# A change to a kernel

A Trainium2 kernel in raw Bass. Each change is traced through the code before it is run; then its result is given, and at the end why.

## The inputs

From the reference program:

~~~python
kernel_name = 'mk_gnn_resnorm_d4_gnn_r32_5e09a2'
~~~

The reference program's inputs, by name, type and shape:

~~~text
x: float32 [3125, 128]
src: int32 [50000]
dst: int32 [50000]
edge_attr_128: float32 [50000, 128]
L0_gnn_u: float32 [1, 64]
L0_gnn_W1a: float32 [256, 256]
L0_gnn_b1a: float32 [256]
L0_gnn_W1b: float32 [256, 256]
L0_gnn_b1b: float32 [256]
L0_gnn_W2a: float32 [384, 256]
L0_gnn_b2a: float32 [256]
L0_gnn_W2b: float32 [256, 128]
L0_gnn_b2b: float32 [128]
L1_gnn_W1: float32 [128, 128]
L1_gnn_att_src1: float32 [4, 32]
L1_gnn_att_dst1: float32 [4, 32]
L1_gnn_b1: float32 [128]
L1_gnn_W2: float32 [128, 128]
L1_gnn_att_src2: float32 [1, 128]
L1_gnn_att_dst2: float32 [1, 128]
L1_gnn_b2: float32 [128]
L2_gnn_Ws0: float32 [128, 256]
L2_gnn_Wn0: float32 [128, 256]
L2_gnn_b0: float32 [256]
L2_gnn_Ws1: float32 [256, 256]
L2_gnn_Wn1: float32 [256, 256]
L2_gnn_b1: float32 [256]
L2_gnn_Ws2: float32 [256, 128]
L2_gnn_Wn2: float32 [256, 128]
L2_gnn_b2: float32 [128]
L3_gnn_mlp_w: float32 [128, 128]
L3_gnn_mlp_b: float32 [128]
L3_gnn_scale: float32 [128]
~~~

## The kernel

This version passes the check below. Parts that the changes do not touch are left out, as marked.

~~~python
from contextlib import ExitStack
import concourse.bass as bass
from concourse import mybir
F32 = mybir.dt.float32
BF16 = mybir.dt.bfloat16
I32 = mybir.dt.int32
ALU = mybir.AluOpType
ACT = mybir.ActivationFunctionType
AX_X = mybir.AxisListType.X
P = 128
N_NODES, N_EDGES, D = 3125, 50000, 128
NB = -(-N_EDGES // P)
NT = 26
NODES = NT * P
S = NB + NT - 1
G = 4
UNROLL = 4
NG = S // G
CH = 98
NCH = 4
BCH = S // 4
COLS = 416
NCOL = NODES // COLS
PAD_NODE = NODES - 1
RING_GROUPS = {"mlp": 12, "sage0": 13, "sage1": 13, "sage2": 13}
RING_FIRST = {"mlp": 9, "sage0": 0, "sage1": 0, "sage2": 0}
NBG = -(-NB // G)
# ... lines 28 to 32 left out
assert NG % UNROLL == 0 and UNROLL % 2 == 0 and S % (2 * G) == 0 and NCH * CH >= NB and NCOL * COLS == NODES and S <= 512 and NT * P > N_NODES + 1
# ... lines 34 to 40 left out
    at, out = 0, {}
# ... lines 42 to 47 left out
PASSES = ["mlp", "gat1", "gat2", "sage0", "sage1", "sage2", "pool"]
ROW = {"mlp": 256, "gat1": D + HEADS, "gat2": D + 1, "sage0": 128, "sage1": 256, "sage2": 128, "pool": 128}
SUMS = {"mlp": 2 * P + 1, "gat1": D + 2 * HEADS, "gat2": D + 2, "sage0": P, "sage1": 2 * P, "sage2": P, "pool": 2 * D}
# ... lines 51 to 68 left out
def fills_read(upto, who):
    return sum(f[2] == who for f in FILLS[:upto])
def packs(per):
    return [list(range(a, min(a + per, NT))) for a in range(0, NT, per)]
SAGE = ["sage0", "sage1", "sage2"]
SQUARED = ["mlp", "gat1", "gat2", "sage0", "sage1", "sage2", "pool"]
SUMMED_ON_DVE = ["mlp", "gat1", "gat2", "sage1", "pool"]
def ring_counts():
    out, had = {}, [0] * max(RING_GROUPS.values())
    for k, n in RING_GROUPS.items():
        for j in range(NBG):
            had[j % n] += 16 * min(G, NB - j * G)
            out[k, j] = had[j % n]
    return out
RING_COUNT = ring_counts()
def program(nc, edges_i, src_blocks, ea_blocks, ea_rows, x_rows, xT_in, wpack, rpack, out):
    with ExitStack() as ctx:
        def sb(name, shape, dt=F32):
            return ctx.enter_context(nc.sbuf_tensor(name, shape, dt))
        def sem(name):
            return ctx.enter_context(nc.semaphore(name))
        table = {k: nc.dram_tensor(f"table_{k}", (NODES, ROW[k]), F32, kind="Internal").ap() for k in PASSES}
# ... lines 91 to 96 stand in the diff
        big = sb("big", [P, 6, NODES])
        x_sb = sb("x_sb", [P, NT, D])
        xT = sb("xT", [P, NODES])
        h_sb = sb("h_sb", [P, NT, D + 2 * HEADS])
        y_sb = sb("y_sb", [P, NT, D])
        w_sb = sb("w_sb", [P, W_COLS])
        r_sb = sb("r_sb", [P, R_COLS])
        ident = sb("ident", [P, P])
        ones = sb("ones", [P, P])
        iota_i = sb("iota_i", [P, S], I32)
        iota = sb("iota", [P, S])
        part_i = sb("part_i", [P, 1], I32)
# ... lines 109 to 116 stand in the diff
        neg_one = sb("neg_one", [P, 1])
        src_block = sb("src_block", [P, NB], I32)
        zeros = sb("zeros", [1, 512])
        adst = sb("adst", [P, NT, 3 * HEADS], BF16)
        Wc = sb("Wc", [P, 2, 256])
        bc = sb("bc", [3, 256], BF16)
        bc_left = sb("bc_left", [3, 2, 256])
        gcat = {"gat1": sb("gcat1", [P, D + 2 * HEADS]), "gat2": sb("gcat2", [P, D + 2])}
        att_block = sb("att_block", [P, 2 * HEADS])
        head_mask = sb("head_mask", [P, HEADS])
        small = sb("small", [P, 8, NT * HEADS])
        stat = sb("stat", [P, 3, NT])
        inv_row = sb("inv_row", [P, NT])
        chain = sb("chain", [P, 64])
        rows = sb("rows", [P, 2, G, 256])
        onehot = sb("onehot", [P, 2, G, P])
        ea_sb = sb("ea_sb", [P, 2, G, P])
        s_run = sb("s_run", [P, 2, G * P])
        w_run = sb("w_run", [P, 2, G * P])
        flat = big[:, :, :].rearrange("p a n -> p (a n)")
        def part_of_big(at, n):
            return flat[:, at:at + n]
        def groups_in(tile, first=0):
            words = tile.rearrange("p g f -> p (g f)") if len(tile.shape) == 3 else tile
            return [words[:, at:at + G * P].rearrange("p (g e) -> p g e", g=G) for at in range(first, words.shape[1], G * P)]
# ... lines 142 to 150 left out
        lo = 3 * NODES
# ... lines 152 to 155 left out
        assert NT * SUMS["mlp"] <= MLP_RING and MLP_RING + RING_GROUPS["mlp"] * G * ROW["mlp"] <= 6 * NODES
        rel_b = ea_sb[:, :, :, :].rearrange("p b g e -> p (b g e)")[:, 0:512].bitcast(BF16)\
            .rearrange("p (b n) -> p b n", b=2)
        def ring_of_gat(k):
            return part_of_big(GAT_RING_AT, GAT_RING * ROW[k]).rearrange("p (r f) -> p r f", f=ROW[k])
        rel_T = part_of_big(GAT_RING_AT + GAT_RING * ROW["gat1"], 512).bitcast(BF16).rearrange("p (b n) -> p b n", b=2)
        assert GAT_RING_AT + GAT_RING * ROW["gat1"] + 512 <= 6 * NODES
        y_words = y_sb[:, :, :].rearrange("p t f -> p (t f)")
# ... lines 164 to 179 left out
        edges_in = part_of_big(0, 2048).bitcast(I32)
        edges_f = part_of_big(2048, 2048).rearrange("p (k c e) -> p k c e", k=4, c=NCH)
        sel = part_of_big(4096, NCH * S).rearrange("p (c s) -> p c s", c=NCH)
        moved = part_of_big(5760, S)
        tile_f = part_of_big(6176, S)
        block_f = part_of_big(6592, S)
        ends = part_of_big(7008, NT)
        below = part_of_big(7040, NCH * NT).rearrange("p (c t) -> p c t", c=NCH)
        chunk_part = part_of_big(7150, NCH)
        key = part_of_big(7155, 1)
# ... lines 190 to 195 stand in the diff
            at = lo if k == "sage2" else 0
            return part_of_big(at, NT * SUMS[k]).rearrange("p (t f) -> p t f", t=NT)
        spare = big[:, 2, :]
        node_sums = ps[:, 0:7, :].rearrange("p a n -> p (a n)")[:, 0:NODES].rearrange("p (t f) -> p t f", t=NT)
        slot_f = {"mlp": ea_sb[0:1, 0, :, :].rearrange("p g e -> p (g e)")[:, 0:S], "sage": s_run[0:1, 0, 0:S]}
        over = {"mlp": ea_sb[0:1, 1, :, :].rearrange("p g e -> p (g e)")[:, 0:S], "sage": s_run[0:1, 1, 0:S]}
        big_rows = big[:, 3:5, :].rearrange("p a n -> p (a n)").rearrange("p (t f) -> p t f", t=NT)
        y_flat = y_sb[:, :, :].rearrange("p t f -> p (t f)")
        hidden = h_sb[:, :, :].rearrange("p t f -> p (t f)")[:, 0:8 * COLS].rearrange("p (k u n) -> p k u n", k=2, u=4)
        flags = y_sb[0:3, 0:NT // 2, :].rearrange("p t f -> p (t f)").bitcast(BF16)
        bc_sum = small[0:3, 0:3, :].rearrange("p a n -> p (a n)")[:, 0:256]
        def groups_at(at, n):
            return groups_in(part_of_big(at, n * G * P))
        sweep_ea = {"sage0": groups_at(3 * NODES, 2), "sage2": groups_at(4 * NODES, 2)}
# ... lines 210 to 215 stand in the diff
        weighted_edges = part_of_big(2 * NODES, POOL_RING * G * 2 * D).rearrange("p (r f) -> p r f", f=2 * D)
        assert len(pool_ea) == len(pool_below) == POOL_LOADS and POOL_RING == RING_GROUPS["sage0"]
        assert NT * SUMS["pool"] <= 2 * NODES and POOL_RING * G * 2 * D <= 4 * NODES and CH * NCH == NBG * G
        def size_of(j):
            return min(G, NB - j * G)
        def words(buf, j):
            return buf.rearrange("p g e -> p (g e)")[:, 0:size_of(j) * P]
        def blocks_of(blocks, j):
            return blocks[j * G:j * G + size_of(j), :, :].rearrange("b p e -> p b e")
        def bank_groups(bank):
# ... lines 226 to 236 left out
        def over_tiles(row):
            return row.unsqueeze(1).to_broadcast([P, NT, D])
# ... lines 239 to 253 left out
        fill_done, read_by = sem("fill_done"), {"act": sem("read_by_act"), "dve": sem("read_by_dve")}
# ... lines 255 to 280 left out
        ea_loaded = [sem("ea_loaded0"), sem("ea_loaded1")]
        edge_product, pre_ready, parts_ready, elu_ready = (
            sem("edge_product"), sem("pre_ready"), sem("parts_ready"), sem("elu_ready"))
        rel_loaded = [sem("rel_loaded0"), sem("rel_loaded1")]
        squares_ready, term_done, rel_ready = sem("squares_ready"), sem("term_done"), sem("rel_ready")
        batch_gathered = [sem(f"batch_gathered{q}") for q in range(3)]
        masks_loaded = [sem("masks_loaded0"), sem("masks_loaded1")]
        terms_joined, logits_ready, logits_turned = sem("terms_joined"), sem("logits_ready"), sem("logits_turned")
        ends_ready, ends_turned = sem("ends_ready"), sem("ends_turned")
# ... lines 290 to 296 stand in the diff
        pool_gathered = [sem(f"pool_gathered{q}") for q in range(POOL_GATHER)]
        pool_ea_loaded = [sem(f"pool_ea_loaded{q}") for q in range(POOL_LOADS)]
        below_loaded = [sem(f"below_loaded{q}") for q in range(POOL_LOADS)]
        below_turned, edge_terms_ready, values_ready = sem("below_turned"), sem("edge_terms_ready"), sem("values_ready")
        exp_ready, edges_scaled = sem("exp_ready"), sem("edges_scaled")
        def has(g, back=0):
            return not isinstance(g, int) or 0 <= g - back < NG
        def early(x, n):
            return isinstance(x, int) and x < n
# ... lines 306 to 335 left out
        def ring_of(k):
            at = {"mlp": MLP_RING, "sage0": 0, "sage1": 0, "sage2": 2 * NODES}[k]
            return part_of_big(at, RING_GROUPS[k] * G * ROW[k]).rearrange("p (r f) -> p r f", f=ROW[k])
        def sums_before(k):
            return G * NG * sum(p in SUMMED_ON_DVE for p in PASSES[:PASSES.index(k)])
        def own_columns_at(g):
            return g % 6 == 5 and g // 6 < 2 * NCOL
        def own_rows_at(g):
            return g % 12 == 11 and g // 12 < NPACK
        block = ctx.enter_context(nc.Block())
        @block.sync
        def _(sp):
            sp.dma_start(edges_in[0:CH, :], edges_i).then_inc(edges_loaded, 16)
            sp.dma_start(xT[:, :], xT_in).then_inc(x_loaded, 16)
            def write_parts(to, rows_sb, per, ready):
                units = packs(per)
                for i in range(TABLE_PARTS):
                    lo, hi = (-(-len(units) * k // TABLE_PARTS) for k in (i, i + 1))
                    tiles = slice(units[lo][0], units[hi - 1][-1] + 1)
                    sp.wait_ge(*ready(hi - 1))
                    sp.dma_start(to[:, tiles, :], rows_sb[:, tiles, :]).then_inc(table_written, 16)
# ... lines 357 to 364 left out
            def load_ea(g, b, freed, at):
                if not early(g, 2):
                    sp.wait_ge(freed, at + g - 1)
                for j, blk in enumerate(step_values(mybir.EngineType.SP, block_i, g, NB - 1)):
                    sp.dma_start(ea_sb[:, b, j, :], ea_blocks[bass.ds(blk, 1), :, :].rearrange("o p e -> p (o e)"))\
                      .then_inc(ea_loaded[b], 16)
            def load_rows_of(rows_in_dram, to, loaded, g, b):
                sp.dma_start(to[:, b, :],
                             rows_in_dram[bass.ds(g * G, G), :].rearrange("s e -> (s e)").partition_broadcast(P))\
# ... lines 374 to 377 left out
            sp.wait_ge(sel_ready, 1)
            sp.wait_ge(slots_ready, 1)
            slots(sp, lambda g, b: load_ea(g, b, edge_product, 0), 0)
            def attention_rows(k):
                n, heads = GAT[k]
                sp.wait_ge(rows_stored, 192)
                sp.wait_ge(acc_zeroed, PASSES.index(k) + 1)
                for g in range(NG):
                    if g % BATCH == 0:
                        x = g // BATCH
                        if x >= 2:
                            sp.wait_ge(below_max_ready, n * NK + x - 1)
                        for h in range(heads):
                            for m, mask_rows in enumerate((neg_rows, end_rows)):
                                sp.dma_start(masks[h * STEPS:(h + 1) * STEPS, x % 2, m, :],
                                             mask_rows[x * STEPS:(x + 1) * STEPS, :]).then_inc(masks_loaded[x % 2], 16)
                    if g >= 2:
# ... lines 395 to 406 stand in the diff
                          .then_inc(sweep_stored[(j - 1) % 2], 16)
            def store_below():
                for b in range(2):
                    sp.wait_ge(sweep_stored[b], 16 * (NBG // 2))
                for i in range(NBG + 1):
                    j = NBG - 1 - i
                    if i < NBG:
                        if i >= 2:
                            sp.wait_ge(below_done, i - 1)
                        sp.dma_start(prefix["sage2"][i % 2][:, 0:size_of(j), :], blocks_of(prefix_blocks, j))\
# ... lines 417 to 422 stand in the diff
                          .then_inc(sweep_stored[(i - 1) % 2], 16)
            def load_edge_features():
                sp.wait_ge(summed, base["sage2"] + NG)
                for b in range(2):
                    sp.wait_ge(sweep_stored[b], 16 * NBG)
                for j in range(NBG):
                    q = j % POOL_LOADS
                    if j >= POOL_LOADS:
                        sp.wait_ge(below_turned, j - POOL_LOADS + 1)
                    sp.dma_start(pool_below[q][:, 0:size_of(j), :], blocks_of(below_blocks, j)).then_inc(below_loaded[q], 16)
                    if j >= POOL_LOADS:
                        sp.wait_ge(edges_scaled, j - POOL_LOADS + 1)
                    sp.dma_start(pool_ea[q][:, 0:size_of(j), :], blocks_of(ea_rows, j)).then_inc(pool_ea_loaded[q], 16)
# ... lines 436 to 439 left out
            write_table("sage0", x_sb[:, :, :], norms=2)
            store_prefixes()
            write_table("sage1", low, "p1", 2)
            write_table("sage2", h_sb[:, :, 0:D], "p2", 4)
# ... lines 444 to 448 left out
            for u, tiles in enumerate(packs(4)):
                sp.wait_ge(x_ready, 3 * NPACK + u + 1)
                at = slice(tiles[0], min(tiles[-1] + 1, full))
                if at.start < at.stop:
                    sp.dma_start(out_tiles[:, at, :], x_sb[:, at, :]).then_inc(out_written, 16)
            sp.dma_start(out[full * P:N_NODES, :], x_sb[0:N_NODES - full * P, full, :]).then_inc(out_written, 16)
            sp.wait_ge(out_written, 16 * (1 + -(-full // 4)))
        @block.gpsimd
        def _(pool):
# ... lines 458 to 460 left out
            def gather_blocks(k, freed, at, lag):
                ring, n = ring_of(k), RING_GROUPS[k]
                pool.wait_ge(table_written, 16 * TABLE_PARTS * (PASSES.index(k) + 1))
                for j in range(NBG):
# ... lines 465 to 485 left out
            def gather_rows_of_pool():
                pool.wait_ge(table_written, 16 * TABLE_PARTS * (PASSES.index("pool") + 1))
                for j in range(NBG):
# ... lines 489 to 492 left out
                    for i in range(size_of(j)):
# ... lines 494 to 501 left out
            gather_blocks("sage0", summed, base["sage0"], LAG)
            gather_blocks("sage1", summed, base["sage1"], LAG)
            gather_blocks("sage2", summed, base["sage2"], LAG)
            gather_rows_of_pool()
        @block.tensor
        def _(pe):
            pe.wait_ge(below_ready, 1)
            for c in range(NCH):
                mm = pe.matmul(ps[0:NT - 1, 0, 0:1], below[0:CH, c, 0:NT - 1], ones[0:CH, 0:1],
                               start=(c == 0), stop=(c == NCH - 1))
# ... lines 512 to 534 left out
            def column_products(name, terms_of):
                for c in range(NCOL):
# ... lines 537 to 543 left out
            def turn_rows(name, of, ready, before=0):
                for u, tiles in enumerate(packs(4)):
                    bank = fill(name, u)
                    pe.wait_ge(ready, before + u + 1)
                    for i, t in enumerate(tiles):
                        mm = pe.transpose(bank[:, i * P:(i + 1) * P], of(t), ident[:, :])
# ... lines 550 to 555 left out
            for n, k in enumerate((0, 1)):
                for c in range(NCH):
                    mm = pe.matmul(ps[:, 2 + n, 0:S], edges_f[0:CH, k, c, :], sel[0:CH, c, :],
                                   start=(c == 0), stop=(c == NCH - 1))
                mm.then_inc(cols_moved, 1)
            for q in range(4):
                at = slice(q * BCH, (q + 1) * BCH)
                for n, k in enumerate((1, 2, 3)):
                    for c in range(NCH):
                        pe.matmul(ps[0:BCH, 5 + q % 2, n * P:(n + 1) * P], sel[0:CH, c, at], edges_f[0:CH, k, c, :],
                                  start=(c == 0), stop=(c == NCH - 1))
# ... lines 567 to 579 left out
            for k in range(2):
                pe.matmul(bank[0:3, 0:256], weight("b1b", 0, k, 1).to_broadcast([P, 3]), weight("W2a", 1 + k),
                          start=(k == 0), stop=False)
            pe.wait_ge(read_by["dve"], fills_read(FIRST_FILL["Wc"] + 2, "dve"))
            for m in range(2):
                mm = pe.matmul(bank[0:3, 0:256], neg_one[:, :].to_broadcast([P, 3]), Wc[:, m, :], start=False, stop=(m == 1))
# ... lines 586 to 614 left out
            for m in range(2):
                for u, tiles in enumerate(packs(4)):
                    bank = fill("mT", 7 * m + u)
                    pe.wait_ge(mean_ready, u + 1)
                    for i, t in enumerate(tiles):
                        mm = pe.transpose(bank[:, i * P:(i + 1) * P], mean[:, t, m * P:(m + 1) * P], ident[:, :])
                    mm.then_inc(fill_done, 1)
            for u, tiles in enumerate(packs(4)):
                bank = fill("flag", u)
                for i, t in enumerate(tiles):
                    mm = pe.matmul(bank[0:3, i * P:(i + 1) * P], mean[:, t, 2 * P:2 * P + 1].to_broadcast([P, 3]), ident[:, :],
# ... lines 626 to 639 left out
            def attention_pass(k):
# ... lines 641 to 655 left out
                def turn_logits(x):
# ... lines 657 to 659 left out
                    pe.transpose(ps[0:R, 1, 0:P], logits[:, 0:R], ident[:, :]).then_inc(logits_turned, 1)
# ... lines 661 to 678 left out
                def turn_weights(x):
# ... lines 680 to 683 left out
                    for i in range(2):
                        mm = pe.transpose(ps[:, 2 + x % 2, i * R:(i + 1) * R], weights_T[0:R, i, :], ident[0:R, 0:R])
# ... lines 686 to 706 left out
            turn_rows("gT", lambda t: y_sb[:, t, :], g1_ready)
# ... lines 708 to 712 left out
            def clear_sums():
                for bank in range(7):
                    n = min(512, NODES - bank * 512)
                    pe.matmul(ps[:, bank, 0:n], ones[0:1, :], zeros[0:1, 0:n], start=True, stop=False,
                              skip_group_check=True)
            def sum_pass(k):
# ... lines 719 to 721 left out
                for g in range(NG):
# ... lines 723 to 725 left out
                    blocks = min(g, NBG - 1)
# ... lines 727 to 729 left out
                        return ring[:, bass.ds(slots_of[j], 1), half * P:(half + 1) * P].rearrange("p o f -> p (o f)")
                    for j in range(G):
                        to = node_sums[:, bass.ds(tiles[j], 1), :].rearrange("p o f -> p (o f)")
                        mm = pe.matmul(to, onehot_of(k, g)[:, j, :], row(j, 0), start=False, stop=False, skip_group_check=True)
                    if k == "sage1":
                        if g:
                            pe.wait_ge(accumulated, sums_before(k) + G * g)
                        for j in range(G):
                            mm = pe.matmul(ps[:, 7, j * P:(j + 1) * P], onehot_of(k, g)[:, j, :], row(j, 1),
                                           start=True, stop=True)
# ... lines 740 to 765 stand in the diff
                c, m = divmod(u, 2)
                pe.matmul(ps[:, 7, 0:COLS], weight("Ws0", 0, m * P, P), xT[:, c * COLS:(c + 1) * COLS],
                          start=True, stop=True).then_inc(self_done, 1)
            def row_self_term(u):
                pe.wait_ge(self_read, 2 * NCOL + u)
                for i, t in enumerate(packs(4)[u]):
                    to = ps[:, 7, i * D:(i + 1) * D]
                    pe.matmul(to, big[:, 0, pick(t)], weight("Ws2", 0), start=True, stop=False)
# ... lines 774 to 780 stand in the diff
            turn_rows("aT", lambda t: y_sb[:, t, :], agg_scaled)
            pe.wait_ge(read_by["act"], fills_read(FIRST_FILL["sh0"], "act"))
            column_products("sh0", lambda m: [(weight("Wn0", 0, m * P, P), sum_T[:, 0, :])])
            pe.wait_ge(hidden_ready, 2 * NCOL)
            row_products("p1", 2, 256, [(big[:, 4, :], weight("Wn1", 0)), (big[:, 5, :], weight("Wn1", 1))], None)
            pe.wait_ge(read_by["act"], fills_read(FIRST_FILL["sh1"], "act"))
            sum_pass("sage1")
            pe.wait_ge(agg_scaled, 2 * NPACK)
            for c in range(NCOL):
                at = slice(c * COLS, (c + 1) * COLS)
                for m in range(2):
                    bank = fill("sh1", 2 * c + m)
                    pe.matmul(bank[:, 0:COLS], weight("Ws1", 0, m * P, P), big[:, 4, at], start=True, stop=False)
                    for t in range(at.start // P, -(-at.stop // P)):
                        lo, hi = max(at.start, t * P), min(at.stop, (t + 1) * P)
                        pe.matmul(bank[:, lo - at.start:hi - at.start], (h_sb if m == 0 else y_sb)[:, t, 0:P],
                                  ident[:, lo - t * P:hi - t * P], start=False, stop=False)
# ... lines 798 to 802 left out
            sum_pass("sage2")
            pe.wait_ge(sums_read, 3 * NPACK)
            def turn_below(j):
# ... lines 806 to 809 left out
                for i in range(size_of(j)):
                    mm = pe.matmul(bank_groups(q)[:, i, :], pool_below[q][:, i, :], ident[:, :], start=True, stop=True)
                mm.then_inc(below_turned, 1)
            def sum_edges(g):
                slots_of = step_ints(mybir.EngineType.PE, slot_i["sage"], g, POOL_RING * G - 1)
                pe.wait_ge(edges_scaled, min(g, NBG - 1) + 1)
# ... lines 816 to 823 left out
            for q in range(NG + 2):
                if q < NBG:
# ... lines 826 to 828 left out
            for u, tiles in enumerate(packs(4)):
                bank = fill("last", 2 * u)
                pe.wait_ge(agg3_ready, u + 1)
                for i, t in enumerate(tiles):
                    mm = pe.transpose(bank[:, i * P:(i + 1) * P], y_sb[:, t, :], ident[:, :])
# ... lines 834 to 840 left out
        def _(act):
# ... lines 842 to 847 left out
            act.dma_start(r_sb[:, :], rpack.rearrange("o n -> (o n)").partition_broadcast(P)).then_inc(weights_loaded, 16)
# ... lines 849 to 870 left out
                    ins = act.activation(onehot[:, b, j, :], iota[:, 0:P], ACT.Square,
                                         bias=values[:, bass.ds(x * G + j, 1)], scale=-1.0)
                ins.then_inc(squares_ready, 1)
            def mark_edges(nth, x, b):
                act.wait_ge(squares_ready, SQUARED.index(nth) * NG + x + 1)
                act.activation(onehot[:, b], onehot[:, b], ACT.Relu, bias=ones[:, 0:1], scale=-1.0)\
                   .then_inc(onehot_ready, 1)
            act.wait_ge(rows_ready, 1)
            for q in range(4):
# ... lines 880 to 887 stand in the diff
            def exponentials_of_hidden(g):
                act.wait_ge(pre_ready, g + 1)
                if g >= 2:
                    act.wait_ge(elu_ready, g - 1)
                act.activation(halves[g % 2], pre(g % 2), ACT.Relu, scale=-1.0).then_inc(parts_ready, 1)
                act.wait_ge(parts_ready, 2 * g + 1)
                act.activation(halves[g % 2], halves[g % 2], ACT.Exp, scale=-1.0).then_inc(parts_ready, 1)
            act.wait_ge(tables_ready, 1)
            for g in range(NG):
# ... lines 897 to 912 left out
            for c in range(NCOL):
# ... lines 914 to 983 left out
            def relu_columns(name, bias, to):
                for c in range(NCOL):
# ... lines 986 to 989 left out
            def mark_pass(k):
                for g in range(NG):
                    if k == "sage0" and g == len(sage_onehots) - 2:
                        act.wait_ge(slots_ready, 2)
                    mark_nodes_of(k, g)
            mark_pass("sage0")
            copy_turned("aT", big[:, 0, :])
            for c in range(NCOL):
# ... lines 998 to 1005 left out
            mark_pass("sage2")
            norm(3)
            for q in range(NG):
                mark_nodes_of("pool", q)
                if q < NBG:
# ... lines 1011 to 1013 left out
                    at, n = q % POOL_RING * G, size_of(q)
# ... lines 1015 to 1021 left out
        def _(dve):
# ... lines 1023 to 1033 left out
            link(dve.tensor_scalar(ident[:, :], iota[:, 0:P], part[:, 0:1], None, ALU.is_equal))
            dve.wait_ge(edges_loaded, 16)
            dve.tensor_copy(edges_f[0:CH].rearrange("p k c e -> p (k c e)"), edges_in[0:CH, :])
            link(dve.tensor_scalar(ends[:, :], iota[:, 0:NT], float(P), float(P), ALU.mult, ALU.add))
            for c in range(NCH):
                dve.tensor_scalar(chunk_part[:, c:c + 1], part[:, :], float(NCH), float(c), ALU.mult, ALU.add)
                ins = dve.tensor_scalar(below[0:CH, c, :], ends[0:CH, :], edges_f[0:CH, 1, c, P - 1:P], None, ALU.is_gt)
# ... lines 1041 to 1050 left out
            for c in range(NCH):
                ins = dve.tensor_scalar(sel[0:CH, c, :], block_f[0:CH, :], chunk_part[0:CH, c:c + 1], None, ALU.is_equal)
            ins.then_inc(sel_ready, 1)
            def find_slots(k):
                n = RING_GROUPS[{"mlp": "mlp", "sage": "sage0"}[k]] * G
# ... lines 1056 to 1067 left out
            for u, tiles in enumerate(packs(2)):
                dve.tensor_tensor(big_rows[:, tiles[0]:tiles[-1] + 1, :],
                                  filled("tab0", u).rearrange("p (t f) -> p t f", t=2)[:, 0:len(tiles), :],
                                  spread("b1a").unsqueeze(1).to_broadcast([P, len(tiles), 256]), ALU.add)\
# ... lines 1072 to 1077 left out
            for q in range(4):
                dve.wait_ge(rows_moved, q + 1)
                bank = ps[0:BCH, 5 + q % 2, :]
                link(dve.tensor_scalar(tile_col[0:BCH, q:q + 1], bank[:, 3 * P:3 * P + 1], float(P), None, ALU.mult))
                for m in range(2):
                    link(dve.tensor_copy(row_f[0:BCH, q, m, :], bank[:, (1 + m) * P:(2 + m) * P]))
                    link(dve.tensor_tensor(row_f[0:BCH, q, m, :], bank[:, 0:P], row_f[0:BCH, q, m, :], ALU.not_equal))
                    dve.tensor_scalar(row_b[0:BCH, q, 2 * m, :], row_f[0:BCH, q, m, :], NEG, None, ALU.mult)
                ins = dve.tensor_scalar(row_b[0:BCH, q, 1, :], bank[:, 0:P], tile_col[0:BCH, q:q + 1], None,
                                        ALU.subtract)
# ... lines 1088 to 1094 stand in the diff
                dve.tensor_scalar(border_rows[0:CH, kind, :], border_f[0:CH, :], NEG, None, ALU.mult).then_inc(borders_made, 1)
                dve.wait_ge(borders_made, kind + 1)
            dve.tensor_reduce(step_of_row, ident[:, :].rearrange("p (h s) -> p s h", h=HEADS), AX_X, ALU.add)
            dve.tensor_reduce(head_of_row, ident[:, :].rearrange("p (h s) -> p h s", h=HEADS), AX_X, ALU.add)
            dve.tensor_scalar(off_diagonal, ident[0:HEADS, 0:HEADS], -1.0, -NEG, ALU.add, ALU.mult)
            link(dve.tensor_reduce(head_mask[:, :], ident[:, :].rearrange("p (c h) -> p h c", h=HEADS), AX_X, ALU.add))
            for i in range(2):
                dve.tensor_scalar(att_block[:, i * HEADS:(i + 1) * HEADS], head_mask[:, :],
                                  weight("att1", 0, i, 1), None, ALU.mult).then_inc(terms_built, 1)
            dve.wait_ge(terms_built, 2)
# ... lines 1105 to 1133 left out
            def add_node_terms(g):
                slots_of = step_ints(mybir.EngineType.DVE, slot_i["mlp"], g, RING_GROUPS["mlp"] * G - 1)
                blocks = min(g, NBG - 1)
# ... lines 1137 to 1155 left out
            def split_bias():
                dve.wait_ge(read_by["dve"], fills_read(FIRST_FILL["Wc"] + 3, "dve"))
                for i in range(3):
# ... lines 1159 to 1161 left out
                    link(dve.tensor_scalar(piece, piece, ident[0:3, i:i + 1], None, ALU.mult))
# ... lines 1163 to 1180 left out
            for tiles in packs(4):
                at = slice(tiles[0], tiles[-1] + 1)
                dve.tensor_tensor(mean[:, at, :], mean[:, at, :],
                                  inv_row[:, at].unsqueeze(2).to_broadcast([P, len(tiles), SUMS["mlp"]]), ALU.mult)\
                   .then_inc(mean_ready, 1)
            dve.wait_ge(x_rows_loaded, 16)
            for c in range(NCOL):
                if c < NPACK:
                    at = slice(packs(4)[c][0], packs(4)[c][-1] + 1)
                    dve.tensor_tensor(x_sb[:, at, :], x_sb[:, at, :],
                                      spread("b2b").unsqueeze(1).to_broadcast([P, len(packs(4)[c]), D]), ALU.add)\
# ... lines 1192 to 1199 left out
            def per_node(a):
                return a.unsqueeze(2).to_broadcast([P, a.shape[1], D])
# ... lines 1202 to 1212 left out
            def norm(n, *makers):
                first = (n - 1) * NPACK
                def sum_rows_of(u):
                    dve.wait_ge(y_made, first + u + 1)
                    dve.tensor_reduce(stat[:, 0, of_pack(u)], y_sb[:, of_pack(u), :], AX_X, ALU.add)\
                       .then_inc(row_summed, 1)
                def center(u):
                    dve.wait_ge(row_summed, first + u + 1)
                    dve.scalar_tensor_tensor(y_sb[:, of_pack(u), :], per_node(stat[:, 0, of_pack(u)]), 1.0 / D,
                                             y_sb[:, of_pack(u), :], ALU.mult, ALU.subtract).then_inc(centered, 1)
# ... lines 1223 to 1231 left out
                for u in range(NPACK):
                    dve.scalar_tensor_tensor(x_sb[:, of_pack(u), :], y_sb[:, of_pack(u), :], -1.0,
                                             per_node(stat[:, 0, of_pack(u)]), ALU.mult, ALU.mult).then_inc(x_ready, 1)
                dve.wait_ge(x_ready, first + NPACK)
            def join_mlp(u):
                dve.wait_ge(bias_added, u + 1)
                dve.tensor_tensor(y_sb[:, of_pack(u), :], bank_rows("out0", u), x_sb[:, of_pack(u), :], ALU.add)\
# ... lines 1239 to 1254 left out
            def attention_pass(k):
# ... lines 1256 to 1273 left out
                def make_logits(x):
# ... lines 1275 to 1278 left out
                    loads = sum(1 for p in GAT for y in range(NK) if (GAT[p][0], y) <= (n, x) and y % 3 == x % 3)
# ... lines 1280 to 1286 left out
                def find_ends(x):
                    b = x % 2
                    before = sum(16 * 2 * GAT[p][1] for p in GAT for y in range(NK)
# ... lines 1290 to 1296 left out
                    four = sweeps[0:R, P - 3:P + 1].unsqueeze(2).to_broadcast([R, 4, heads])
                    dve.tensor_tensor(row_ends[0:R, 0:4 * heads].rearrange("p (i h) -> p i h", i=4), four,
                                      head_of_row[0:R, 0:heads].unsqueeze(1).to_broadcast([R, 4, heads]), ALU.mult)\
                       .then_inc(ends_ready, 1)
                def run_carries(x):
# ... lines 1302 to 1305 left out
                    old = carries[0:heads, 0:1]
                    if x:
                        link(dve.tensor_copy(old, carries[0:heads, last_U:last_U + 1]))
                    dve.tensor_tensor_scan(carries[0:heads, 1:last_U + 1], any_start, last, old, ALU.add, ALU.max)
# ... lines 1310 to 1312 left out
                    if x:
                        link(dve.tensor_tensor(drop, old, carries[0:heads, first_V:first_V + 1], ALU.subtract))
                        dve.tensor_scalar(drop, drop, 0.0, None, ALU.min)
                    inits = carries[0:heads, :].rearrange("p (k s) -> p k s", k=2)[:, :, 0:STEPS]
                    dve.tensor_tensor(carries_spread[0:heads, 0:2 * R].rearrange("p (k h s) -> p k h s", k=2, h=heads),
                                      inits.unsqueeze(2).to_broadcast([heads, 2, heads, STEPS]),
                                      ident[0:heads, 0:heads].unsqueeze(1).unsqueeze(3)
                                      .to_broadcast([heads, 2, heads, STEPS]), ALU.mult).then_inc(carries_ready, 1)
                def find_maxima(x):
                    b = x % 2
                    dve.wait_ge(carries_turned, batch_at + x + 1)
                    if x:
                        dve.scalar_tensor_tensor(tile_scale[:, 0:heads], ps[:, 1, 2 * P + 4:2 * P + 4 + heads], -1.0,
                                                 first_node[:, b:b + 1].to_broadcast([P, heads]), ALU.add, ALU.mult)
# ... lines 1327 to 1336 left out
                def weigh(g):
# ... lines 1338 to 1343 left out
                    p = head_rows(both[:, 0:R])[:, steps, :].unsqueeze(2).to_broadcast([P, G, D // heads, heads])
# ... lines 1345 to 1349 left out
                def add_sums(g):
                    tiles = step_ints(mybir.EngineType.DVE, tile_i, g, NT - 1)
                    if g % BATCH == 0 and g:
                        dve.wait_ge(accumulated, sums_before(k) + G * g)
                        old = acc[:, bass.ds(tiles[0], 1), 0:D + heads].rearrange("p o (f h) -> p (o f) h", h=heads)
                        link(dve.tensor_tensor(old, old, tile_scale[:, 0:heads].unsqueeze(1)
                                               .to_broadcast([P, D // heads + 1, heads]), ALU.mult))
# ... lines 1357 to 1373 left out
            def attention_output(k, acc, bias):
# ... lines 1375 to 1397 left out
                def over(a, u):
                    return a[:, of_pack(u), :].unsqueeze(2).to_broadcast([P, len(packs(4)[u]), D // heads, heads])
                def heads_of(a, u):
                    return a[:, of_pack(u), 0:D].rearrange("p t (f h) -> p t f h", h=heads)
                def weigh_edges(u):
                    dve.tensor_tensor(heads_of(y_sb, u), heads_of(acc, u), over(sm(3), u), ALU.mult)\
# ... lines 1404 to 1407 left out
                def add_loop(u):
                    dve.wait_ge(edges_weighed, first + u + 1)
                    dve.wait_ge(loops_weighed, first + u + 1)
                    dve.tensor_tensor(y_sb[:, of_pack(u), :], y_sb[:, of_pack(u), :], loop[:, of_pack(u), :], ALU.add)\
                       .then_inc(loops_added, 1)
                def add_bias(u):
                    dve.wait_ge(loops_added, first + u + 1)
                    row = spread(bias).unsqueeze(1).to_broadcast([P, len(packs(4)[u]), D])
                    dve.tensor_tensor(y_sb[:, of_pack(u), :], y_sb[:, of_pack(u), :], row, ALU.add)\
# ... lines 1417 to 1420 left out
            def positive_side(u):
                dve.wait_ge(g_low, u + 1)
                dve.tensor_scalar(y_sb[:, of_pack(u), :], y_sb[:, of_pack(u), :], 0.0, None, ALU.max)\
                   .then_inc(positive_ready, 1)
            def join_elu(u):
                dve.wait_ge(positive_ready, u + 1)
                dve.scalar_tensor_tensor(y_sb[:, of_pack(u), :],
                                         spare.rearrange("p (t f) -> p t f", t=NT)[:, of_pack(u), :], -1.0,
                                         y_sb[:, of_pack(u), :], ALU.add, ALU.add).then_inc(g1_ready, 1)
# ... lines 1430 to 1432 left out
            def join_attention(u):
                dve.wait_ge(attended, NPACK + u + 1)
                dve.tensor_tensor(y_sb[:, of_pack(u), :], y_sb[:, of_pack(u), :], x_sb[:, of_pack(u), :], ALU.add)\
# ... lines 1436 to 1444 left out
            def add_wide(g):
                tiles = step_values(mybir.EngineType.DVE, tile_i, g, NT - 1)
                dve.wait_ge(summed, base["sage1"] + g + 1)
                accumulate("sage1", g, tiles, lambda j: ps[:, 7, j * P:(j + 1) * P].unsqueeze(1),
                           lambda t: y_sb[:, bass.ds(t, 1), :])
            def scaled_sums(u, to):
                return dve.tensor_tensor(to[:, of_pack(u), 0:D], node_sums[:, of_pack(u), :],
                                         per_node(inv_row[:, of_pack(u)]), ALU.mult)
            dve.sem_inc(acc_zeroed, 1)
            def add_column_bias(u):
                c, m = divmod(u, 2)
                dve.wait_ge(self_done, u + 1)
                dve.tensor_scalar(big[:, 4 + m, c * COLS:(c + 1) * COLS], ps[:, 7, 0:COLS],
# ... lines 1458 to 1470 stand in the diff
                if own_columns_at(g):
                    add_column_bias(g // 6)
                if g < NBG:
                    find_prefix(g)
            sum_pass("sage0")
            for u in range(NPACK):
                scaled_sums(u, y_sb).then_inc(agg_scaled, 1)
            dve.wait_ge(agg_scaled, NPACK)
            dve.sem_inc(sums_read, NPACK)
            dve.wait_ge(self_read, 2 * NCOL)
            for u in range(2 * NCOL):
# ... lines 1482 to 1485 left out
            zero("sage1", y_sb[:, :, :])
            sum_pass("sage1")
            for u in range(NPACK):
                link(scaled_sums(u, h_sb))
                dve.tensor_tensor(y_sb[:, of_pack(u), :], y_sb[:, of_pack(u), :], per_node(inv_row[:, of_pack(u)]),
                                  ALU.mult).then_inc(agg_scaled, 1)
            dve.wait_ge(agg_scaled, 2 * NPACK)
            dve.sem_inc(sums_read, NPACK)
            dve.sem_inc(acc_zeroed, 1)
            dve.wait_ge(read_by["act"], fills_read(FIRST_FILL["last"], "act"))
            def add_row_bias(u):
                n = len(packs(4)[u])
                dve.wait_ge(self_done, 2 * NCOL + u + 1)
                row = spread("sb2").unsqueeze(1).to_broadcast([P, n, D])
                bank = ps[:, 7, 0:n * D].rearrange("p (t f) -> p t f", f=D)
                dve.tensor_tensor(y_sb[:, of_pack(u), :], bank, row, ALU.add).then_inc(self_read, 1)
# ... lines 1502 to 1516 stand in the diff
            dve.memset(carry[:, :], 0.0).then_inc(maxima_done, 1)
            dve.wait_ge(maxima_done, 1)
            for g in range(NG):
                if own_rows_at(g):
                    add_row_bias(g // 12)
                if g < NBG:
                    subtract_maxima(g)
            dve.wait_ge(self_read, 2 * NCOL + NPACK)
            sum_pass("sage2")
            def join_sage(u):
                for t in packs(4)[u]:
                    ins = dve.scalar_tensor_tensor(y_sb[:, t, :], node_sums[:, t, :], inv_row[:, t:t + 1], y_sb[:, t, :],
                                                   ALU.mult, ALU.add)
                ins.then_inc(sums_read, 1)
            def add_residual(u):
                dve.wait_ge(sums_read, 2 * NPACK + u + 1)
                dve.scalar_tensor_tensor(y_sb[:, of_pack(u), :], y_sb[:, of_pack(u), :], 0.0, x_sb[:, of_pack(u), :],
# ... lines 1534 to 1537 left out
            def join_edges(j):
                q, n = j % POOL_LOADS, size_of(j)
                rows_of, bank = pool_rows[j % POOL_GATHER][:, 0:n, :], bank_groups(q)[:, 0:n, :]
                gathers = 16 * sum(size_of(i) for i in range(j % POOL_GATHER, j + 1, POOL_GATHER))
# ... lines 1542 to 1546 left out
            def scale_edges(j):
                at, n = j % POOL_RING * G, size_of(j)
# ... lines 1549 to 1556 left out
            for q in range(NG + 3):
                if q < NBG:
# ... lines 1559 to 1561 left out
                if 1 <= q <= NBG:
# ... lines 1563 to 1571 left out
            def divide(u):
                dve.wait_ge(totals_inverted, u + 1)
                dve.tensor_tensor(y_sb[:, of_pack(u), :], acc[:, of_pack(u), 0:D], totals(u), ALU.mult)\
                   .then_inc(agg3_ready, 1)
            def add_mlp_bias(u):
                bank = filled("last", 2 * u + 1)[:, 0:len(packs(4)[u]) * D].rearrange("p (t f) -> p t f", f=D)
                row = spread("mlp_b").unsqueeze(1).to_broadcast([P, len(packs(4)[u]), D])
                dve.tensor_tensor(y_sb[:, of_pack(u), :], bank, row, ALU.add).then_inc(read_by["dve"], 1)
            def scale_output(u):
                dve.wait_ge(read_by["dve"], fills_read(FIRST_FILL["last"] + 2 * u + 2, "dve"))
                row = spread("scale").unsqueeze(1).to_broadcast([P, len(packs(4)[u]), D])
                dve.scalar_tensor_tensor(y_sb[:, of_pack(u), :], y_sb[:, of_pack(u), :], 0.0, row, ALU.max, ALU.mult)\
                   .then_inc(y_half, 1)
            def add_both_residuals(u):
                dve.wait_ge(y_half, u + 1)
                dve.scalar_tensor_tensor(y_sb[:, of_pack(u), :], x_sb[:, of_pack(u), :], 2.0, y_sb[:, of_pack(u), :],
# ... lines 1588 to 1590 left out
def lay_out(inputs):
    import numpy as np
    a = {k: np.asarray(v) for k, v in inputs.items()}
    n = NCH * CH * P
# ... lines 1595 to 1602 left out
    edges_i = np.ascontiguousarray(np.stack(tables).reshape(4, CH, NCH, P).transpose(1, 0, 2, 3)).reshape(CH, -1)
# ... lines 1604 to 1607 left out
    x_rows = np.zeros((NODES, D), np.float32)
# ... lines 1609 to 1635 left out
def kernel(**inputs):
# ... lines 1637 to 1641 left out
    for name, a in lay_out(inputs).items():
        arrays[f"in_{name}"] = a
        args.append(nc.dram_tensor(f"in_{name}", a.shape, _mybir.dt.from_np(a.dtype), kind="ExternalInput").ap())
    args.append(nc.dram_tensor("out_0", (N_NODES, D), F32, kind="ExternalOutput").ap())
# ... lines 1646 to 1648 left out
~~~

## The check

Each version is built for the chip and then run in the instruction-level simulator with its race detector on. The run must end, and the outputs must be finite and agree with the reference within bounds. A version can fail by a data race, a semaphore race, a deadlock, NaN or inf, wrong values, a read of memory that it has not written, or a refusal by the build. The simulator fills memory that was never written with NaN and refuses most reads of bytes that still belong to an earlier tile.

## Change 1, to the kernel above

~~~diff
--- before.py
+++ after.py
@@ -91,6 +91,7 @@
         neg_rows = nc.dram_tensor("neg_rows", (S, P), BF16, kind="Internal").ap()
         rel_rows = nc.dram_tensor("rel_rows", (S, P), BF16, kind="Internal").ap()
         end_rows = nc.dram_tensor("end_rows", (S, P), BF16, kind="Internal").ap()
+        borders = nc.dram_tensor("borders", (CH, 2, NCH * P), BF16, kind="Internal").ap()
         prefix_blocks = nc.dram_tensor("prefix_blocks", (NB, P, P), F32, kind="Internal").ap()
         below_blocks = nc.dram_tensor("below_blocks", (NB, P, P), F32, kind="Internal").ap()
         ps = ctx.enter_context(nc.psum_tensor("ps", [P, 8, 512], F32))
@@ -109,8 +110,6 @@
         part = sb("part", [P, 1])
         src_idx = sb("src_idx", [P, S], I32)
         dst_rel = sb("dst_rel", [P, S])
-        ident_b = sb("ident_b", [P, P], BF16)
-        border_rows = sb("border_rows", [P, 2, NCH * P], BF16)
         tile_i = sb("tile_i", [1, S], I32)
         block_i = sb("block_i", [1, S], I32)
         slot_i = {"mlp": sb("slot_mlp", [1, S], I32), "sage": sb("slot_sage", [1, S], I32)}
@@ -190,6 +189,7 @@
         tile_col = part_of_big(7580, 4)
         row_f = part_of_big(7600, 4 * 2 * P).rearrange("p (q k e) -> p q k e", q=4, k=2)
         border_f = y_sb[:, :, :].rearrange("p t f -> p (t f)")[:, 0:NCH * P]
+        border_rows = y_sb[:, :, :].rearrange("p t f -> p (t f)")[:, NCH * P:2 * NCH * P].bitcast(BF16).rearrange("p (k e) -> p k e", k=2)
         row_b = part_of_big(8640, 4 * 3 * P // 2).bitcast(BF16).rearrange("p (q k e) -> p q k e", q=4, k=3)
         sum_T = big[:, 0:3, :]
         def sum_rows(k):
@@ -210,6 +210,9 @@
         prefix = {"sage0": groups_at(3 * NODES + 1024, 2), "sage2": groups_at(4 * NODES + 1024, 2)}
         below_out = groups_at(4 * NODES + 2048, 2)
         carry = small[:, 7, 0:2]
+        def border_pair(at):
+            return part_of_big(at, G * P).bitcast(BF16).rearrange("p (b e) -> p b e", b=2)
+        sweep_border = {"sage0": border_pair(3 * NODES + 2048), "sage2": border_pair(5 * NODES)}
         pool_rows = groups_in(y_flat[:, 0:POOL_GATHER * G * P])
         pool_ea = [buf for b in range(2) for buf in groups_in(rows[:, b])]
         pool_below = [buf for run in (s_run, w_run) for b in range(2) for buf in groups_in(run[:, b, :])]
@@ -290,7 +293,8 @@
         carries_ready, carry_scaled, carries_turned = sem("carries_ready"), sem("carry_scaled"), sem("carries_turned")
         below_max_ready, weights_ready, weights_turned, weighed = (
             sem("below_max_ready"), sem("weights_ready"), sem("weights_turned"), sem("weighed"))
-        borders_made, borders_spread = sem("borders_made"), sem("borders_spread")
+        borders_made, borders_stored = sem("borders_made"), sem("borders_stored")
+        border_loaded = [sem("border_loaded0"), sem("border_loaded1")]
         sweep_loaded = [sem("sweep_loaded0"), sem("sweep_loaded1")]
         sweep_stored = [sem("sweep_stored0"), sem("sweep_stored1")]
         prefix_done, maxima_done, below_done = sem("prefix_done"), sem("maxima_done"), sem("below_done")
@@ -395,12 +399,15 @@
                         sp.wait_ge(rel_ready, n * NG + g - 1)
                     load_rows_of(rel_rows, rel_b, rel_loaded, g, g % 2)
             def store_prefixes():
+                sp.wait_ge(borders_stored, 16)
                 for j in range(NBG + 1):
                     if j < NBG:
                         if j >= 2:
                             sp.wait_ge(prefix_done, j)
                         sp.dma_start(sweep_ea["sage0"][j % 2][:, 0:size_of(j), :], blocks_of(ea_blocks, j))\
                           .then_inc(sweep_loaded[j % 2], 16)
+                        sp.dma_start(sweep_border["sage0"][:, j % 2, :], borders[j:j + 1, 0, :].rearrange("o e -> (o e)").partition_broadcast(P))\
+                          .then_inc(border_loaded[j % 2], 16)
                     if j:
                         sp.wait_ge(prefix_done, j + 1)
                         sp.dma_start(blocks_of(prefix_blocks, j - 1), prefix["sage0"][(j - 1) % 2][:, 0:size_of(j - 1), :])\
@@ -417,6 +424,8 @@
                           .then_inc(sweep_loaded[i % 2], 16)
                         sp.dma_start(sweep_ea["sage2"][i % 2][:, 0:size_of(j), :], blocks_of(ea_blocks, j))\
                           .then_inc(sweep_loaded[i % 2], 16)
+                        sp.dma_start(sweep_border["sage2"][:, i % 2, :], borders[j:j + 1, 1, :].rearrange("o e -> (o e)").partition_broadcast(P))\
+                          .then_inc(border_loaded[i % 2], 16)
                     if i:
                         sp.wait_ge(below_done, i)
                         sp.dma_start(blocks_of(below_blocks, j + 1), below_out[(i - 1) % 2][:, 0:size_of(j + 1), :])\
@@ -740,26 +749,10 @@
                     mm.then_inc(summed, 1)
                     if k == "sage0":
                         if own_columns_at(g):
-                            pe.wait_ge(prefix_done, g + 1)
                             column_self_term(g // 6)
-                        if g < NBG:
-                            spread_borders(0, g, prefix_done, g + 1 if g else 0)
                     if k == "sage2":
                         if own_rows_at(g):
-                            pe.wait_ge(below_done, g)
                             row_self_term(g // 12)
-                        if g < NBG:
-                            spread_borders(1, NBG - 1 - g, below_done, g)
-            def spread_borders(kind, j, read, times):
-                if times:
-                    pe.wait_ge(read, times)
-                owns = sum(own_columns_at(h) for h in range(j + 1)) if kind == 0 else \
-                    2 * NCOL + sum(own_rows_at(h) for h in range(NBG - j))
-                if owns:
-                    pe.wait_ge(self_read, owns)
-                n = size_of(j) * P
-                pe.matmul(ps[:, 7, 0:n], ident_b[0:CH, j:j + 1].to_broadcast([CH, P]), border_rows[0:CH, kind, 0:n],
-                          start=True, stop=True).then_inc(borders_spread, 1)
             def column_self_term(u):
                 if u:
                     pe.wait_ge(self_read, u)
@@ -774,7 +767,6 @@
                     mm = pe.matmul(to, big[:, 1, pick(t)], weight("Ws2", 1), start=False, stop=True)
                 mm.then_inc(self_done, 1)
             pe.wait_ge(slots_ready, 2)
-            pe.wait_ge(borders_made, 2)
             pe.wait_ge(read_by["act"], fills_read(FIRST_FILL["aT"], "act"))
             sum_pass("sage0")
             pe.wait_ge(sums_read, NPACK)
@@ -880,8 +872,9 @@
                 act.dma_start(neg_rows[q * BCH:(q + 1) * BCH, :], row_b[0:BCH, q, 0, :]).then_inc(rows_stored, 16)
                 act.dma_start(rel_rows[q * BCH:(q + 1) * BCH, :], row_b[0:BCH, q, 1, :]).then_inc(rows_stored, 16)
                 act.dma_start(end_rows[q * BCH:(q + 1) * BCH, :], row_b[0:BCH, q, 2, :]).then_inc(rows_stored, 16)
+            act.wait_ge(borders_made, 2)
+            act.dma_start(borders, border_rows[0:CH, :, :]).then_inc(borders_stored, 16)
             act.wait_ge(rows_stored, 192)
-            act.wait_ge(borders_made, 2)
             mean = sum_rows("mlp")
             zeros = ones[:, 0:1].unsqueeze(2).to_broadcast([P, NT, SUMS["mlp"]])
             act.activation(mean, zeros, ACT.Copy, scale=0.0).then_inc(acc_zeroed, 1)
@@ -1088,7 +1081,6 @@
                 ins.then_inc(rows_ready_parts, 1)
             dve.wait_ge(rows_ready_parts, 4)
             dve.drain().then_inc(rows_ready, 1)
-            dve.tensor_copy(ident_b[:, :], ident[:, :])
             for kind, other in enumerate((2, 3)):
                 link(dve.tensor_tensor(border_f[0:CH, :].rearrange("p (c e) -> p c e", c=NCH), edges_f[0:CH, 1], edges_f[0:CH, other],
                                        ALU.not_equal))
@@ -1458,13 +1450,13 @@
                                   weight("sb0", 0)[:, m:m + 1], None, ALU.add).then_inc(self_read, 1)
             def find_prefix(j):
                 b, n = j % 2, size_of(j) * P
-                dve.wait_ge(borders_spread, j + 1)
+                dve.wait_ge(border_loaded[b], 16 * (j // 2 + 1))
                 dve.wait_ge(sweep_loaded[b], 16 * (j // 2 + 1))
                 if j >= 2:
                     dve.wait_ge(sweep_stored[b], 16 * (j // 2))
                 dve.wait_ge(prefix_done, j + 1)
                 old = prefix["sage0"][1 - b].rearrange("p g e -> p (g e)")[:, G * P - 1:G * P]
-                dve.tensor_tensor_scan(words(prefix["sage0"][b], j), ps[:, 7, 0:n], words(sweep_ea["sage0"][b], j), old,
+                dve.tensor_tensor_scan(words(prefix["sage0"][b], j), sweep_border["sage0"][:, b, 0:n], words(sweep_ea["sage0"][b], j), old,
                                        ALU.add, ALU.max).then_inc(prefix_done, 1)
             dve.memset(prefix["sage0"][1][:, G - 1, P - 1:P], 0.0).then_inc(prefix_done, 1)
             for g in range(NG):
@@ -1502,15 +1494,15 @@
             def subtract_maxima(i):
                 j = NBG - 1 - i
                 b, n = i % 2, size_of(j) * P
-                dve.wait_ge(borders_spread, NBG + i + 1)
+                dve.wait_ge(border_loaded[b], 16 * (NBG // 2) + 16 * (i // 2 + 1))
                 dve.wait_ge(sweep_loaded[b], 16 * (NBG // 2) + 32 * (i // 2 + 1))
                 if i >= 2:
                     dve.wait_ge(sweep_stored[b], 16 * (NBG // 2) + 16 * (i // 2))
-                maxima = ps[:, 7, 0:n]
-                dve.tensor_tensor_scan(maxima[:, ::-1], maxima[:, ::-1], words(prefix["sage2"][b], j)[:, ::-1], carry[:, b:b + 1],
+                maxima = words(prefix["sage2"][b], j)
+                dve.tensor_tensor_scan(maxima[:, ::-1], sweep_border["sage2"][:, b, 0:n][:, ::-1], maxima[:, ::-1], carry[:, b:b + 1],
                                        ALU.add, ALU.max).then_inc(maxima_done, 1)
                 dve.wait_ge(maxima_done, 2 * i + 2)
-                dve.tensor_copy(carry[:, 1 - b:2 - b], ps[:, 7, 0:1]).then_inc(maxima_done, 1)
+                dve.tensor_copy(carry[:, 1 - b:2 - b], maxima[:, 0:1]).then_inc(maxima_done, 1)
                 dve.tensor_tensor(words(below_out[b], j), words(sweep_ea["sage2"][b], j), maxima, ALU.subtract)\
                    .then_inc(below_done, 1)
                 dve.wait_ge(maxima_done, 2 * i + 3)
~~~

### Trace

1. The hunks in order.
   - h1 adds DRAM `borders` (98, 2, 512) BF16.
   - h2 drops SBUF `ident_b` and `border_rows`.
   - h3 makes `border_rows` a view of `y_sb`, words 512 to 1023.
   - h4 adds `sweep_border` in `big`.
   - h5 swaps semaphore `borders_spread` for `borders_stored` and `border_loaded[2]`.
   - h6 and h7 add SP loads of border rows in `store_prefixes` and `store_below`.
   - h8 and h9 remove `spread_borders` and its PE waits on `prefix_done`, `below_done` and `borders_made`.
   - h10 adds the ACT store of `border_rows` and moves the `borders_made` wait up.
   - h11 drops the copy into `ident_b`.
   - h12 and h13 make the DVE scans read SBUF, and the reversed scan write in place into `prefix["sage2"]`.

2. Constants: NB = 391, S = 416, NG = 104, NBG = 98, NODES = 3328, NCOL = 8. `borders` has CH = 98 rows, and j runs 0..97, so `borders[j:j+1, 0, :]` stays inside. It gives 512 values, broadcast to [128, 512], and the destination `[:, j % 2, :]` has the same shape and dtype. The last group uses n = 3*128 = 384 of them.

3. Does `sweep_border` overlap a live buffer?
   - sage0: `sweep_ea` is 9984..11007, `prefix` 11008..12031, and the border pair 12032..12543, below 4*NODES = 13312. The sage0 ring is 0..6655. The self terms write planes 4 and 5.
   - sage2: the ring is 6656..13311, `sweep_ea` 13312.., `prefix` 14336.., `below_out` 15360..16383, and the border pair 16640..17151 at the start of plane 5.
   - Plane 5 was last used as sage1 input. SP reaches `store_below` after `write_table("sage2", h_sb[:, :, 0:D], "p2", 4)`, whose data follow sage1. No printed overlap exists.

4. Do the `border_loaded` counts hold?
   - sage0: j = 0 waits 16, j = 50 waits 416 on semaphore 0, and j = 97 waits 784 on semaphore 1. Each semaphore gets 49 increments of 16, which is 784.
   - sage2 starts at 16*49 + 16 = 800 and ends at 1568. The counts agree.
   - Can two loads of one slot be in flight? Load j waits `prefix_done >= j`. The memset gives 1 and `find_prefix(j-2)` brings the count to j, so the earlier scan has consumed both the load and the slot. In sage2, load i waits `below_done >= i - 1`, reached by subtraction i - 2. One load per slot is in flight.

5. Does SP deadlock with DVE? SP issues load 0, load 1, then waits `prefix_done` 2 to store 0. `find_prefix(0)` needs only the memset count 1 and the loads. Mid-run at j = 50, SP waits 50, met by scan 48. At j = 98 it waits 99, met by scan 97. No cycle is found. `borders_stored` needs only the ACT store after `borders_made` 2, which DVE gives during setup.

6. PE without the removed waits: bank 7 in sage0 and sage2 now holds self terms alone. `column_self_term(u)` waits `self_read` u, and DVE increments it after reading the bank, for u = 0..15 at g = 5, 11, .., 95. `row_self_term(u)` waits 16 + u. In sage1, bank 7 is closed by `pe.wait_ge(agg_scaled, 2 * NPACK)`. Removing the border matmuls takes away their bank sharing and opens no new pair.

7. The scans: data0 is a BF16 SBUF view, data1 is FP32 SBUF, and both start at partition 0, so the two-quadrant warning of the Trainium skill's VectorE page does not apply. The reversed scan writes each element over the data1 element of the same index. Values match the old path, whose matmul spread the same BF16 borders exactly.
   - The carry copy reads `maxima[:, 0:1]`, now in a prefix slot that SP reloads. The wait `maxima_done` 2i + 2 precedes the copy (memset 1, two per trip).
   - The reload waits on `below_done`, given by the subtraction, which sits after the copy on DVE. The PSUM page calls VectorE's queue strict FIFO, so the older read is ahead of the signalling one. This closes.

8. Who writes `border_rows` before its store? DVE writes both kinds, each with `.then_inc(borders_made, 1)`, and ACT waits for 2 before `act.dma_start(borders, border_rows[0:CH, :, :])`. `border_f` is words 0..511 and `border_rows` words 512..1023, so they do not overlap. SP waits `borders_stored` 16 before reading DRAM. The producer side is ordered.

9. Who may overwrite the source of that store? Formerly `border_rows` was its own tensor. Now it lies in `y_sb`, tiles 4 to 7, partitions 0 to 97, and `y_sb` is reused:
   - `flags` is `y_sb[0:3, 0:NT // 2, :]`, words 0..1663 of partitions 0 to 2.
   - `join_mlp(u)` writes `y_sb[:, of_pack(u), :]`. Pack 1 is tiles 4..7, exactly words 512..1023 on all 128 partitions.
   
   So the question is whether anything makes those writes wait for the DMA's read.

10. The store's only signal is `.then_inc(borders_stored, 16)`. This semaphore is new, so no unchanged line, printed or left out, can wait on it. Its single wait is `sp.wait_ge(borders_stored, 16)` at the head of `store_prefixes`, after `write_table("sage0", x_sb[:, :, :], norms=2)`. That table needs norms 1 and 2, which need `y_sb` to have been overwritten by the MLP and attention outputs. The wait is far too late for `join_mlp`.

11. Could `act.wait_ge(rows_stored, 192)` cover it? The twelve row stores give 12*16 = 192, and the border store adds nothing to that count. They were issued earlier than it, and the DMA page of the Trainium skill says completion is not FIFO per issuing engine, and that only the full 16 means all data landed. ACT moving on past the trigger shows only issue. `borders_made` orders DVE before the DMA, not the DMA before DVE.

12. Does an indirect chain exist? The consumers of `borders` are only SP's sage0 and sage2 loads, and both come later. DVE reaches `join_mlp` through `bias_added` and the fills, none of which needs the borders DMA. In wall time the store is likely finished long before, but no edge states it. A read of `y_sb` words 512..1023 by DMA and the DVE write of the same words are unordered.

13. Weighing: addresses, counts, shapes and PSUM sharing close. The one open place is the write-after-read hazard on `y_sb` between the ACT store and the first reuse (`flags` or `join_mlp`). It exists on every schedule as a missing edge, though actual overlap in time is improbable, so values would come out right. A detector that asks for ordering should report it. The forecast is a data race, with some room for a pass if the detector only sees overlap in time.

Verdict before the run: it fails with a data race (chance of passing: 30 in 100).

### Result

The version failed with a data race.

~~~text
RaceCondition: Single-core race (core 0)
WRITE(y_sb) without proper synchronization with prior op READ(y_sb) that updates borders_stored to 16, but this WRITE only waited on borders_stored >= 0. The prior op is SDMA packets on HWDGE queue of Activation (qActDynamicHW) engines 0,1,2,3,4,5,6,7,8,9,10,11,12,13 (#16 on engine 0).
Prior Instruction I-55992 : ACT DMACopy wait:S[borders_made]>=2 out=[dt.bfloat16@borders_set:[[1024, 98], [1, 1024]]] in=[dt.bfloat16@y_sb_set+1024:[[6656, 98], [1, 1024]]] queue=qActDynamicHW mode=Copy oob_is_err=True cce_op=AluOpType.bypass single_packet=False ant_dge_precooked=True  update:S[borders_stored]+=16
Current Instruction I-57273 : ACT Activation wait:S[fill_done]>=35 out=[dt.bfloat16@y_sb_set+1024:[[6656, 3], [1, 512]]] in=[dt.float32@ps_set+1024:[[4096, 3], [1, 512]], 0, 1, 0] func=ActivationFunctionType.Copy  update:S[read_by_act]++1
~~~

## Trying a fix

Steps 9 to 11 found this fault. The message's prior op is the store of `border_rows` under `borders_stored`; the current one is ACT's Activation copy into three partitions at BF16 offset 1024, word 512, the place of `flags`. ACT needs a completion wait before it, early enough for `acc_zeroed` to carry it to DVE.

~~~diff
--- before.py
+++ after.py
@@ -876,4 +876,5 @@
             act.dma_start(borders, border_rows[0:CH, :, :]).then_inc(borders_stored, 16)
             act.wait_ge(rows_stored, 192)
+            act.wait_ge(borders_stored, 16)
             mean = sum_rows("mlp")
             zeros = ones[:, 0:1].unsqueeze(2).to_broadcast([P, NT, SUMS["mlp"]])
~~~

The full 16 proves that the store has read `y_sb` before ACT writes `flags`. The `acc_zeroed` increment comes later and likely carries the order to DVE before `join_mlp`. No cycle arises, since the store needs only `borders_made` 2 from DVE's setup. Left-out early users of `y_sb`, or of the new `sweep_border` places, could still race, but the printed counts and addresses close, so a pass is likely. Chance of passing: 85 in 100.

The patched version passed the check.

The patched version passed and was not run on a chip. The wait cures the fault: the `flags` write now comes after the store's full completion count. ACT gives up overlapping that store with what follows on its queue, such as the zeroing of `mean`. That `acc_zeroed` carries the order to `join_mlp` rests on left-out lines, as the try's "likely" says; the pass draws no report against it.

## Why change 1 failed

The deciding rule is in the DMA page of the Trainium skill: of a DMA's own count, only the full completion increment shows that it is done; ACT, which issued the store, has no exemption here. Before the change, `border_rows` was a tensor of its own that PE matmuls read, so reuse of `y_sb` could not touch it.

On a chip the hazard is real, but the write also waits for `fill_done` to reach 35; how much later that is, and whether data would be corrupted, no run shows.

The trace in hindsight. Steps 9 to 11 decided it, and they hold. The message reports the `flags` write, the first of the two reuses that step 9 lists. It also answers step 13's doubt about a detector that "only sees overlap in time": it asks for an ordering edge. Step 12's "In wall time the store is likely finished long before" is a guess that no run shows, and so is step 13's "improbable". Step 10 leans on the left-out body of `write_table`, but the message's "only waited on borders_stored >= 0" settles the point for the `flags` write. For the second reuse, `join_mlp`, the patched version draws no report, and the chain from ACT to DVE is not fully printed.

To carry over. When the source of a DMA lies in a buffer that is shared with other uses, find every later write to those bytes, including those through other views and by the issuing engine itself. Check that each comes after something that proves that DMA complete, such as a wait on its full completion count.
